# Layer 1: the previous tile's layer-norm and gate tail, and the z projection, moved later in the 48-step schedule, with new storage for the squares

A Trainium2 kernel in raw Bass, reviewed for correctness before it was run.

## The reference

~~~python
import numpy as np
import jax
import jax.numpy as jnp
def _softmax(x, axis=-1):
    return jax.nn.softmax(x, axis=axis)
def _gelu(x):
    return jax.nn.gelu(x, approximate=True)
def _silu(x):
    return jax.nn.silu(x)
def _sigmoid(x):
    return jax.nn.sigmoid(x)
def _layernorm(x, axis=-1, eps=1e-5):
    m = jnp.mean(x, axis=axis, keepdims=True)
    v = jnp.var(x, axis=axis, keepdims=True)
    return (x - m) / jnp.sqrt(v + eps)
def _scatter_add(tgt, idx, src, axis=0):
    return tgt.at[idx].add(src)
def _segment_sum(src, seg, n):
    return jax.ops.segment_sum(src, seg, n)
kernel_name = 'mk_conv_seq_d2_conv_nchw96_2a3662'
def setup_inputs(seed: int = 0):
    np.random.seed(seed)
    _w = jnp.asarray
    def _rec_inputs():
        import jax
        import jax.numpy as jnp
        _gk = jax.random.key(seed)
        x = 7.572e-06 + 1 * jax.random.normal(jax.random.fold_in(_gk, 1), (32, 96, 56, 56), jnp.float32)
        return x
    x = _rec_inputs()
    def _L0_conv_setup():
        import jax, jax.numpy as jnp
        import numpy as np
        LN_EPS = 1e-05
        key = jax.random.key(seed)
        ks = jax.random.split(key, 8)
        dim, B, H, W = (96, 32, 56, 56)
        return {'x': jax.random.normal(ks[0], (B, dim, H, W), jnp.float32), 'conv_w': jax.random.normal(ks[1], (dim, 1, 7, 7), jnp.float32) * 0.05, 'conv_b': jax.random.normal(ks[2], (dim,), jnp.float32) * 0.05, 'ln_g': jnp.ones((dim,), jnp.float32), 'ln_b': jnp.zeros((dim,), jnp.float32), 'w1': jax.random.normal(ks[3], (dim, 4 * dim), jnp.float32) * 0.05, 'b1': jax.random.normal(ks[4], (4 * dim,), jnp.float32) * 0.05, 'w2': jax.random.normal(ks[5], (4 * dim, dim), jnp.float32) * 0.05, 'b2': jax.random.normal(ks[6], (dim,), jnp.float32) * 0.05, 'layer_scale': jnp.ones((dim, 1, 1), jnp.float32)}
    _L0_conv_all = _L0_conv_setup()
    _L0_conv_in = {k: v for k, v in _L0_conv_all.items() if k in ('conv_w', 'conv_b', 'ln_g', 'ln_b', 'w1', 'b1', 'w2', 'b2', 'layer_scale', )}
    del _L0_conv_all
    def _L1_conv_setup():
        import jax, jax.numpy as jnp
        import numpy as np
        B, C, H, W = (4, 96, 64, 64)
        CS = 8
        DN = 2 * C
        N = 16
        K = 4
        DT_R = (C + 15) // 16
        EPS = 1e-05
        def _ln(x, g, b):
            m = x.mean(-1, keepdims=True)
            v = ((x - m) ** 2).mean(-1, keepdims=True)
            return (x - m) / jnp.sqrt(v + EPS) * g + b
        def _selective_scan(xs, delta, A, Bs, Cs, D):
            Bc, Kk, Dn, L = xs.shape
            uT = xs.transpose(3, 0, 1, 2)
            dT = delta.transpose(3, 0, 1, 2)
            BT = Bs.transpose(3, 0, 1, 2)
            CT = Cs.transpose(3, 0, 1, 2)
            def step(h, inp):
                u_l, d_l, B_l, C_l = inp
                dA = jnp.exp(d_l[..., None] * A)
                h = h * dA + (d_l * u_l)[..., None] * B_l[:, :, None, :]
                y = jnp.einsum('bkdn,bkn->bkd', h, C_l)
                return (h, y)
            h0 = jnp.zeros((Bc, Kk, Dn, A.shape[-1]), xs.dtype)
            _, ys = jax.lax.scan(step, h0, (uT, dT, BT, CT))
            ys = ys.transpose(1, 2, 3, 0)
            return ys + D[None, :, :, None] * xs
        def _ss2d(xh, in_proj_w, conv_w, conv_b, x_proj_w, dt_w, dt_b, A_logs, Ds, outnorm_g, outnorm_b, out_proj_w):
            Bc, Hc, Wc, _ = xh.shape
            L = Hc * Wc
            xz = xh @ in_proj_w
            xc, z = jnp.split(xz, 2, axis=-1)
            xc = xc.transpose(0, 3, 1, 2)
            xc = jax.lax.conv_general_dilated(xc, conv_w, (1, 1), ((1, 1), (1, 1)), feature_group_count=DN)
            xc = jax.nn.silu(xc + conv_b[None, :, None, None])
            x0 = xc.reshape(Bc, DN, L)
            x1 = xc.transpose(0, 1, 3, 2).reshape(Bc, DN, L)
            xs = jnp.stack([x0, x1, x0[:, :, ::-1], x1[:, :, ::-1]], axis=1)
            x_dbl = jnp.einsum('bkdl,kcd->bkcl', xs, x_proj_w)
            dts = x_dbl[:, :, :DT_R]
            Bs = x_dbl[:, :, DT_R:DT_R + N]
            Cs = x_dbl[:, :, DT_R + N:]
            dts = jnp.einsum('bkrl,kdr->bkdl', dts, dt_w)
            delta = jax.nn.softplus(dts + dt_b[None, :, :, None])
            A = -jnp.exp(A_logs).reshape(K, DN, N)
            ys = _selective_scan(xs, delta, A, Bs, Cs, Ds.reshape(K, DN))
            y0 = ys[:, 0]
            y1 = ys[:, 1].reshape(Bc, DN, Wc, Hc).transpose(0, 1, 3, 2).reshape(Bc, DN, L)
            y2 = ys[:, 2, :, ::-1]
            y3 = ys[:, 3, :, ::-1].reshape(Bc, DN, Wc, Hc).transpose(0, 1, 3, 2).reshape(Bc, DN, L)
            y = (y0 + y1 + y2 + y3).transpose(0, 2, 1)
            y = _ln(y, outnorm_g, outnorm_b).reshape(Bc, Hc, Wc, DN)
            y = y * jax.nn.silu(z)
            return y @ out_proj_w
        key = jax.random.key(seed)
        ks = jax.random.split(key, 12)
        s = 0.02
        inp = {'x': jax.random.normal(ks[0], (B, C, H, W), jnp.float32), 'gamma': jnp.ones((C,), jnp.float32), 'beta': jnp.zeros((C,), jnp.float32), 'alpha': jnp.float32(0.5), 'ln1_g': jnp.ones((C,), jnp.float32), 'ln1_b': jnp.zeros((C,), jnp.float32), 'in_proj_w': jax.random.normal(ks[1], (C, 2 * DN), jnp.float32) / np.sqrt(C), 'conv_w': jax.random.normal(ks[2], (DN, 1, 3, 3), jnp.float32) / 3.0, 'conv_b': jnp.zeros((DN,), jnp.float32), 'x_proj_w': jax.random.normal(ks[3], (K, DT_R + 2 * N, DN), jnp.float32) / np.sqrt(DN), 'dt_w': jax.random.normal(ks[4], (K, DN, DT_R), jnp.float32) * DT_R ** (-0.5), 'dt_b': jnp.full((K, DN), -4.6, jnp.float32) + s * jax.random.normal(ks[5], (K, DN), jnp.float32), 'A_logs': jnp.log(jnp.broadcast_to(jnp.arange(1, N + 1, dtype=jnp.float32), (K * DN, N))).copy(), 'Ds': jnp.ones((K * DN,), jnp.float32), 'outnorm_g': jnp.ones((DN,), jnp.float32), 'outnorm_b': jnp.zeros((DN,), jnp.float32), 'out_proj_w': jax.random.normal(ks[6], (DN, C), jnp.float32) / np.sqrt(DN)}
        return inp
    _L1_conv_all = _L1_conv_setup()
    _L1_conv_in = {k: v for k, v in _L1_conv_all.items() if k in ('gamma', 'beta', 'alpha', 'ln1_g', 'ln1_b', 'in_proj_w', 'conv_w', 'conv_b', 'x_proj_w', 'dt_w', 'dt_b', 'A_logs', 'Ds', 'outnorm_g', 'outnorm_b', 'out_proj_w', )}
    del _L1_conv_all
    return {
        "x": x,
        "L0_conv_conv_w": _L0_conv_in["conv_w"],
        "L0_conv_conv_b": _L0_conv_in["conv_b"],
        "L0_conv_ln_g": _L0_conv_in["ln_g"],
        "L0_conv_ln_b": _L0_conv_in["ln_b"],
        "L0_conv_w1": _L0_conv_in["w1"],
        "L0_conv_b1": _L0_conv_in["b1"],
        "L0_conv_w2": _L0_conv_in["w2"],
        "L0_conv_b2": _L0_conv_in["b2"],
        "L0_conv_layer_scale": _L0_conv_in["layer_scale"],
        "L1_conv_gamma": _L1_conv_in["gamma"],
        "L1_conv_beta": _L1_conv_in["beta"],
        "L1_conv_alpha": _L1_conv_in["alpha"],
        "L1_conv_ln1_g": _L1_conv_in["ln1_g"],
        "L1_conv_ln1_b": _L1_conv_in["ln1_b"],
        "L1_conv_in_proj_w": _L1_conv_in["in_proj_w"],
        "L1_conv_conv_w": _L1_conv_in["conv_w"],
        "L1_conv_conv_b": _L1_conv_in["conv_b"],
        "L1_conv_x_proj_w": _L1_conv_in["x_proj_w"],
        "L1_conv_dt_w": _L1_conv_in["dt_w"],
        "L1_conv_dt_b": _L1_conv_in["dt_b"],
        "L1_conv_A_logs": _L1_conv_in["A_logs"],
        "L1_conv_Ds": _L1_conv_in["Ds"],
        "L1_conv_outnorm_g": _L1_conv_in["outnorm_g"],
        "L1_conv_outnorm_b": _L1_conv_in["outnorm_b"],
        "L1_conv_out_proj_w": _L1_conv_in["out_proj_w"],
    }
def reference(x, L0_conv_conv_w, L0_conv_conv_b, L0_conv_ln_g, L0_conv_ln_b, L0_conv_w1, L0_conv_b1, L0_conv_w2, L0_conv_b2, L0_conv_layer_scale, L1_conv_gamma, L1_conv_beta, L1_conv_alpha, L1_conv_ln1_g, L1_conv_ln1_b, L1_conv_in_proj_w, L1_conv_conv_w, L1_conv_conv_b, L1_conv_x_proj_w, L1_conv_dt_w, L1_conv_dt_b, L1_conv_A_logs, L1_conv_Ds, L1_conv_outnorm_g, L1_conv_outnorm_b, L1_conv_out_proj_w):
    import jax
    import jax.numpy as jnp
    def _L0_conv_ref(x, conv_w, conv_b, ln_g, ln_b, w1, b1, w2, b2, layer_scale):
        import jax, jax.numpy as jnp
        import numpy as np
        LN_EPS = 1e-05
        dim = x.shape[1]
        h = jax.lax.conv_general_dilated(x, conv_w, window_strides=(1, 1), padding=((3, 3), (3, 3)), dimension_numbers=('NCHW', 'OIHW', 'NCHW'), feature_group_count=dim)
        h = h + conv_b[None, :, None, None]
        h = jnp.transpose(h, (0, 2, 3, 1))
        mu = jnp.mean(h, axis=-1, keepdims=True)
        var = jnp.var(h, axis=-1, keepdims=True)
        h = (h - mu) * jax.lax.rsqrt(var + LN_EPS) * ln_g + ln_b
        h = jax.nn.gelu(jnp.einsum('bhwc,cf->bhwf', h, w1) + b1, approximate=False)
        h = jnp.einsum('bhwf,fc->bhwc', h, w2) + b2
        h = jnp.transpose(h, (0, 3, 1, 2)) * layer_scale[None]
        return h + x
    def _L1_conv_ref(x, gamma, beta, alpha, ln1_g, ln1_b, in_proj_w, conv_w, conv_b, x_proj_w, dt_w, dt_b, A_logs, Ds, outnorm_g, outnorm_b, out_proj_w):
        import jax, jax.numpy as jnp
        import numpy as np
        B, C, H, W = (4, 96, 64, 64)
        CS = 8
        DN = 2 * C
        N = 16
        K = 4
        DT_R = (C + 15) // 16
        EPS = 1e-05
        def _ln(x, g, b):
            m = x.mean(-1, keepdims=True)
            v = ((x - m) ** 2).mean(-1, keepdims=True)
            return (x - m) / jnp.sqrt(v + EPS) * g + b
        def _selective_scan(xs, delta, A, Bs, Cs, D):
            Bc, Kk, Dn, L = xs.shape
            uT = xs.transpose(3, 0, 1, 2)
            dT = delta.transpose(3, 0, 1, 2)
            BT = Bs.transpose(3, 0, 1, 2)
            CT = Cs.transpose(3, 0, 1, 2)
            def step(h, inp):
                u_l, d_l, B_l, C_l = inp
                dA = jnp.exp(d_l[..., None] * A)
                h = h * dA + (d_l * u_l)[..., None] * B_l[:, :, None, :]
                y = jnp.einsum('bkdn,bkn->bkd', h, C_l)
                return (h, y)
            h0 = jnp.zeros((Bc, Kk, Dn, A.shape[-1]), xs.dtype)
            _, ys = jax.lax.scan(step, h0, (uT, dT, BT, CT))
            ys = ys.transpose(1, 2, 3, 0)
            return ys + D[None, :, :, None] * xs
        def _ss2d(xh, in_proj_w, conv_w, conv_b, x_proj_w, dt_w, dt_b, A_logs, Ds, outnorm_g, outnorm_b, out_proj_w):
            Bc, Hc, Wc, _ = xh.shape
            L = Hc * Wc
            xz = xh @ in_proj_w
            xc, z = jnp.split(xz, 2, axis=-1)
            xc = xc.transpose(0, 3, 1, 2)
            xc = jax.lax.conv_general_dilated(xc, conv_w, (1, 1), ((1, 1), (1, 1)), feature_group_count=DN)
            xc = jax.nn.silu(xc + conv_b[None, :, None, None])
            x0 = xc.reshape(Bc, DN, L)
            x1 = xc.transpose(0, 1, 3, 2).reshape(Bc, DN, L)
            xs = jnp.stack([x0, x1, x0[:, :, ::-1], x1[:, :, ::-1]], axis=1)
            x_dbl = jnp.einsum('bkdl,kcd->bkcl', xs, x_proj_w)
            dts = x_dbl[:, :, :DT_R]
            Bs = x_dbl[:, :, DT_R:DT_R + N]
            Cs = x_dbl[:, :, DT_R + N:]
            dts = jnp.einsum('bkrl,kdr->bkdl', dts, dt_w)
            delta = jax.nn.softplus(dts + dt_b[None, :, :, None])
            A = -jnp.exp(A_logs).reshape(K, DN, N)
            ys = _selective_scan(xs, delta, A, Bs, Cs, Ds.reshape(K, DN))
            y0 = ys[:, 0]
            y1 = ys[:, 1].reshape(Bc, DN, Wc, Hc).transpose(0, 1, 3, 2).reshape(Bc, DN, L)
            y2 = ys[:, 2, :, ::-1]
            y3 = ys[:, 3, :, ::-1].reshape(Bc, DN, Wc, Hc).transpose(0, 1, 3, 2).reshape(Bc, DN, L)
            y = (y0 + y1 + y2 + y3).transpose(0, 2, 1)
            y = _ln(y, outnorm_g, outnorm_b).reshape(Bc, Hc, Wc, DN)
            y = y * jax.nn.silu(z)
            return y @ out_proj_w
        Bb, Cc, Hh, Ww = x.shape
        mean = x.mean(axis=(2, 3), keepdims=True)
        var = ((x - mean) ** 2).mean(axis=(2, 3), keepdims=True)
        x_norm = (x - mean) / jnp.sqrt(var + EPS)
        x_norm = gamma[None, :, None, None] * x_norm + beta[None, :, None, None]
        x_act = jax.nn.silu(x_norm)
        hn, wn = (Hh // CS, Ww // CS)
        xc = x_act.reshape(Bb, Cc, hn, CS, wn, CS).transpose(0, 2, 4, 1, 3, 5)
        xc = xc.reshape(Bb * hn * wn, Cc, CS, CS)
        h = xc.transpose(0, 2, 3, 1)
        h = h + _ss2d(_ln(h, ln1_g, ln1_b), in_proj_w, conv_w, conv_b, x_proj_w, dt_w, dt_b, A_logs, Ds, outnorm_g, outnorm_b, out_proj_w)
        xv = h.transpose(0, 3, 1, 2)
        xv = xv.reshape(Bb, hn, wn, Cc, CS, CS).transpose(0, 3, 1, 4, 2, 5)
        xv = xv.reshape(Bb, Cc, Hh, Ww)
        return x + alpha * xv
    def _gn(v, G=32, eps=1e-5):
        B_, C_, H_, W_ = v.shape
        g = v.reshape(B_, G, C_ // G, H_, W_)
        m = jnp.mean(g, axis=(2, 3, 4), keepdims=True)
        s = jnp.var(g, axis=(2, 3, 4), keepdims=True)
        return ((g - m) / jnp.sqrt(s + eps)).reshape(v.shape)
    def _ln_c(v, eps=1e-6):
        m = jnp.mean(v, axis=1, keepdims=True)
        s = jnp.var(v, axis=1, keepdims=True)
        return (v - m) / jnp.sqrt(s + eps)
    def _ln_t(v, eps=1e-5):
        m = jnp.mean(v, axis=-1, keepdims=True)
        s = jnp.var(v, axis=-1, keepdims=True)
        return (v - m) / jnp.sqrt(s + eps)
    def _to_tokens(v):
        B_, C_, H_, W_ = v.shape
        return v.reshape(B_, C_, H_ * W_).transpose(0, 2, 1)
    def _from_tokens(t, like):
        B_, C_, H_, W_ = like.shape
        return t.transpose(0, 2, 1).reshape(B_, C_, H_, W_)
    x = _L0_conv_ref(x, L0_conv_conv_w, L0_conv_conv_b, L0_conv_ln_g, L0_conv_ln_b, L0_conv_w1, L0_conv_b1, L0_conv_w2, L0_conv_b2, L0_conv_layer_scale)
    x = _L1_conv_ref(x, L1_conv_gamma, L1_conv_beta, L1_conv_alpha, L1_conv_ln1_g, L1_conv_ln1_b, L1_conv_in_proj_w, L1_conv_conv_w, L1_conv_conv_b, L1_conv_x_proj_w, L1_conv_dt_w, L1_conv_dt_b, L1_conv_A_logs, L1_conv_Ds, L1_conv_outnorm_g, L1_conv_outnorm_b, L1_conv_out_proj_w)
    return x
_drawn_inputs = setup_inputs
def setup_inputs(seed=0):
    import zlib
    import numpy as np
    out = dict(_drawn_inputs(seed))
    spreads = {'L0_conv_ln_g': (1.0, 0.2),
     'L0_conv_ln_b': (0.0, 0.372),
     'L0_conv_layer_scale': (1.0, 0.2),
     'L1_conv_gamma': (1.0, 0.2),
     'L1_conv_beta': (0.0, 0.1),
     'L1_conv_ln1_g': (1.0, 0.2),
     'L1_conv_ln1_b': (0.0, 0.1),
     'L1_conv_conv_b': (0.0, 0.314),
     'L1_conv_Ds': (1.0, 0.6),
     'L1_conv_outnorm_g': (1.0, 0.2),
     'L1_conv_outnorm_b': (0.0, 0.337)}
    factors = {'L1_conv_x_proj_w': 7.966, 'L1_conv_dt_w': 8.0, 'L1_conv_dt_b': 8.0, 'L1_conv_A_logs': 8.0}
    for name, (base, spread) in spreads.items():
        noise = np.random.default_rng([zlib.crc32(name.encode()), seed]).standard_normal(out[name].shape)
        drawn = base * np.exp(spread * noise) if base else spread * noise
        out[name] = jnp.asarray(drawn.astype(out[name].dtype))
    for name, factor in factors.items():
        out[name] = (out[name] * factor).astype(out[name].dtype)
    return out
~~~

## The kernel before

This version passed the check below.

Parts that the change does not touch are left out, as marked.

~~~python
from contextlib import ExitStack
import concourse.bass as bass
from concourse import mybir
F32 = mybir.dt.float32
F32R = mybir.dt.float32r
ALU = mybir.AluOpType
ACT = mybir.ActivationFunctionType
C = 96
H = W = 56
PIX = H * W
ROWS = 8
RT = ROWS * W
NR = H // ROWS
STEPS = 2 * NR
HID = 4 * C
HC3 = HID // 128
TAPS = 7
HALF = TAPS // 2
PROWS = HALF + 1
PLOW = [0, TAPS - 1]
PCOLS = TAPS + len(PLOW)
XROWS = H + HALF
CS = 8
WPX = CS * CS
NWX = W // CS
WPI = (H // CS) * NWX
TW = 8
TOK = TW * WPX
DN = 2 * C
NS = 16
RK = 6
JB = 64
NJ = DN // JB
JC = 32
NJC = DN // JC
NG = 128 // JC
MG = NS // NG
WPS = TW // 2
STEP = WPS * MG * WPX
TQ = 64
NE = WPX // TQ
PHASE_J = [0, 1, 0, 1, 2, 3, 2, 3, 4, 5, 4, 5]
PHASE_H = [0, 0, 1, 1] * 3
LAST_STEP = [18, 22]
UPP = len(PHASE_J)
SPP = 2 * UPP
UNITS = 2 * UPP
STEPS1 = 2 * SPP
CD = (2, 2, 2, WPS, NG, MG, WPX)
INPUTS = 2 * NE * NG
LNEPS = 1e-5
ROOT_RESET = 2.0 ** 45
A_LEAST = 1e-20
SP_B = (0.28829348, 0.93149294)
SP_P = (0.26548769, 0.45459964)
NSLOT = 6
SCRATCH = 2048
# ... lines 58 to 63 left out
def layer0(nc, x, conv_w, conv_b, ln_g, ln_b, w1, b1, w2, b2, layer_scale, gamma, beta, alpha, act_d, base_d):
    NB = x.shape[0]
    ctx = ExitStack()
    with ctx:
        def sb(name, shape, dt=F32):
            return ctx.enter_context(nc.sbuf_tensor(name, shape, dt))
        def ps(name, shape):
            return ctx.enter_context(nc.psum_tensor(name, shape, F32))
        def sem(name):
            return ctx.enter_context(nc.semaphore(name))
# ... lines 74 to 137 left out
        LOADS = (3 * PROWS + 1) * 16
        WLOADS = (3 * PROWS + 3 * HALF * len(PLOW) + 12) * 16
        with nc.Block() as block:
# ... lines 141 to 160 left out
            def _(pool):
# ... lines 162 to 199 left out
                for par in range(2):
                    pool.wait_ge(stored[par], NB // 2 * 32)
            @block.tensor
            def _(pe):
                pe.wait_ge(w_built, 2)
                for k in range(HC3):
                    last = nc.tensor.matmul(hid_p[k][:, 0:1], w1_s[:, 128 * k:128 * k + 128], vec[:, 2:3],
                                            start=True, stop=True)
                last.then_inc(bias_p, 1)
# ... lines 209 to 211 left out
                def conv(par, r, part):
                    third = -(-len(taps) // 3)
                    for tap in taps[third * part:third * part + third]:
# ... lines 215 to 217 left out
                        for cb in range(3):
                            src = shifted[:, par, cb, (ROWS * r + down) * W:(ROWS * r + down) * W + RT]
                            dst = conv_p[32 * cb:32 * cb + 32, 0:RT].rearrange("p (i j) -> p i j", j=W)
                            last = nc.tensor.matmul(
                                dst[:, :, lo:hi], cw[:, cb * PCOLS + w, :],
                                src.rearrange("p (i j) -> p i j", j=W)[:, :, lo + e:hi + e],
                                start=tap == taps[0], stop=tap == taps[-1])
                    return last
                def normalise_1(n):
                    pe.wait_ge(h_done, n + 1)
                    nc.tensor.matmul(cen_p[:, 0:RT], center[:], h_sb[:], start=True, stop=True).then_inc(cen_done, 1)
                def normalise_2(n):
                    pe.wait_ge(sq_done, n + 1)
                    nc.tensor.matmul(var_p[:, 0:RT], mean[:], sq[:], start=True, stop=True).then_inc(var_done, 1)
                def conv_ahead(i, s, part, last):
                    if s >= STEPS:
# ... lines 234 to 241 left out
                def body(i, last=False):
                    for s in range(STEPS):
# ... lines 244 to 246 left out
                        for k in range(HC3):
                            nc.tensor.matmul(hid_p[k][:, 0:RT], w1g[:, 128 * k:128 * k + 128], xn[:],
                                             start=True, stop=True).then_inc(up_done, 1)
                        if more:
# ... lines 251 to 255 left out
                        for k in range(HC3):
                            pe.wait_ge(gelu_done, n * HC3 + k + 1)
                            done = nc.tensor.matmul(out_p[:, 0:RT], w2_s[:, k, :], hid[:, k, :],
                                                    start=k == 0, stop=k == HC3 - 1)
                        done.then_inc(down_done, 1)
# ... lines 261 to 272 left out
            def _(act):
                act.wait_ge(loaded_w, WLOADS)
                act.wait_ge(consts, 10)
                def squares(n):
                    act.wait_ge(cen_done, n + 1)
                    nc.scalar.activation(sq[:], cen_p[:, 0:RT], ACT.Square).then_inc(sq_done, 1)
                def deviation(n):
                    nc.scalar.preload_act_table_set("natural_log_exp_and_others")
                    act.wait_ge(var_done, n + 1)
                    nc.scalar.activation(lnv[:], var_p[:, 0:RT], ACT.Ln, bias=eps[:, 0:1]).then_inc(lnv_done, 1)
# ... lines 283 to 327 left out
            def _(dve):
# ... lines 329 to 349 left out
                CUT = 14
# ... lines 351 to 426 left out
                            normalise(i * STEPS + s + 1)
                        if more:
                            conv_below(*ahead, every[CUT:])
                        if not first and s % NR == 0:
                            dve.wait_ge(stored[s // NR], i * 32)
                        add_image(i, s // NR, s % NR)
                        if more:
                            add_below(*ahead)
                        if s == 0 and not first:
                            finish(i - 1, 1)
                        if s == NR:
                            finish(i, 0)
                conv_below(0, 0, every)
                add_below(0, 0)
                conv_below(0, 1, every)
                normalise(0)
                add_below(0, 1)
                body(0, first=True)
                if NB // 2 > 2:
                    with dve.Fori(1, NB // 2 - 1, 1) as i:
                        body(i)
                body(NB // 2 - 1, last=True)
                finish(NB // 2 - 1, 1)
ROW_ONE, ROW_B, ROW_C = RK, 16, 32
N_WLOADS = 4 + 4 + 3 + 1 + 4 * 2 + 2 * 2 * NJ * 5
N_CONSTS = 34 + 128 // TQ
PARTS = [(2 * JB, 0), (JB, 2 * JB)]
PP = [("d01", 0), ("cen", 1), ("m02", 0), ("var", 1), ("s10", 0), ("yf1", -1), ("d02", 0), ("m10", 0),
      ("ymean", -1), ("xin0", 1), ("s11", 0), ("d10", 0), ("m11", 0), ("xin1", 1), ("yvar", -1), ("s12", 0),
      ("d11", 0), ("cv0", 1), ("m12", 0), ("cv1", 1), ("d12", 0), ("xd0", 1), ("s00", 1), ("yout", -1),
      ("m00", 1), ("z0", 1), ("z1", 1), ("s01", 1), ("d00", 1), ("m01", 1), ("xd1", 1), ("yf0", 0), ("s02", 1)]
S_CEN, S_VAR, S_NORM = 1, 3, 5
S_YF, S_YMEAN, S_TAKEN, S_YSQ, S_YVAR, S_SCALED, S_AFFINE, S_GATED, S_YOUT, S_OUT = (
    {46: (0, 0), 6: (-1, 1)}, 9, 11, 12, 18, 20, [21, 22], 24, 34, 36)
S_XIN, S_CONV, S_SILU, S_XD, S_Z = [11, 16], [21, 24], 27, [31, 44], [37, 39]
CHAINS = [(5, 1, 0), (12, 1, 1), (19, 1, 2), (33, 0, 0), (40, 0, 1), (47, 0, 2)]
DUT = {13: (0, 1, 0), 20: (0, 1, 1), 27: (0, 1, 2), 41: (1, 0, 0), 0: (0, 0, 1), 7: (0, 0, 2)}
L_LOG, L_SUM, L_U = 1, 3, 5
S_BT = {10: 1, 35: 0}
BUILD = {19: (0, 0), 20: (0, 2), 21: (0, 1), 22: (0, 3), 24: (1, 0), 25: (1, 2), 26: (1, 1), 27: (1, 3)}
S_YE = [11, 13, 19, 21, 27, 29]
AHEAD, LAG = 4, 5
TURNS = 8
def layer1(nc, ln_g, ln_b, in_w, conv_w, conv_b, xproj_w, dt_w, dt_b, A_logs, Ds, on_g, on_b, out_w, alpha,
           act_d, base_d, cd, out, NT):
    ctx = ExitStack()
    with ctx:
        def sb(name, shape, dt=F32):
            return ctx.enter_context(nc.sbuf_tensor(name, shape, dt))
        def ps(name, shape):
            return ctx.enter_context(nc.psum_tensor(name, shape, F32))
        def sem(name):
            return ctx.enter_context(nc.semaphore(name))
        ident = sb("ident", [128, 128])
        mask = sb("mask", [128, JC])
        mask_q = sb("mask_q", [128, TQ])
        pick_b = sb("pick_b", [128, 2 * NS])
        dt_l = sb("dt_l", [128, 2, NJ, 128])
        xp_l = sb("xp_l", [128, 2, NJ, 128])
        in_g = sb("in_g", [C, 4 * C])
        center = sb("center1", [C, C])
        mean = sb("mean1", [C, C])
        mean_y = sb("mean_y", [128, 128])
        out_l = sb("out_l", [128, 2, C])
        eye3 = sb("eye3", [C, 32])
        cw_t = sb("cw_t1", [C, 2 * NJ, 3])
# ... lines 493 to 512 left out
        sq = sb("sq1", [128, TOK])
        ye1 = sb("ye1", [128, 4, TOK])
        xi = ye1[:, 0:2, :]
        pre = ye1[:, 0:3, :]
        xs = sb("xs", [C, 2 * NJ, TOK])
        u = sb("u", [128, NJ, TOK])
# ... lines 519 to 529 left out
        state = sb("state", [128, NSLOT, TW, MG * WPX])
        ye0 = sb("ye0", [128, NJC, TOK])
        yf = sb("yf", [128, 2, TOK])
        zi = sb("zi", [128, 2, TOK])
        z = sb("z", [128, 2, TOK])
        dlx = nc.dram_tensor("dlx", (2, NJ, 128, TOK), F32, kind="Internal").ap()
# ... lines 536 to 552 left out
        (bt_ready, dg_done, dbu_ready, da_done, scan_done, hc_done, ysum_done, ye_done) = [
            sem(n + "_1") for n in "bt_ready dg_done dbu_ready da_done scan_done hc_done ysum_done ye_done".split()]
        (ysq_done, yln_done, yrs_done, yaff_done, g_done, base_in, stored) = [
            sem(n + "_1") for n in "ysq_done yln_done yrs_done yaff_done g_done base_in stored".split()]
        SHIFTS = 9 * 16
        DUPS = NG * 16
        CDS = 2 * 2 * 16
        CCS = NG * 16
        STORES = TW * 16
# ... lines 562 to 565 left out
        def uses_before(b, name):
            at = [n for n, _ in PP].index(name)
            ahead = sum(off == 1 for _, off in PP)
            if isinstance(b, int) and b <= 0:
                if b < 0:
                    return sum(off == 1 for _, off in PP[:at])
                return ahead + sum(off >= 0 for _, off in PP[:at])
            start = ahead + sum(off >= 0 for _, off in PP)
            if isinstance(b, int) and b == NT - 1:
                return start + (b - 1) * len(PP) + sum(off <= 0 for _, off in PP[:at])
            if isinstance(b, int) and b == NT:
                whole = start + (NT - 2) * len(PP) + sum(off <= 0 for _, off in PP)
                return whole + sum(off < 0 for _, off in PP[:at])
            return b * len(PP) + (start - len(PP) + at)
        def tile_of(b, name):
            return b + dict(PP)[name]
        def turned_by(T, f, j):
            name = f"d{f}{j}"
            return uses_before(T - dict(PP)[name], name)
        def summed_by(T, f, j):
            name = f"m{f}{j}"
            return uses_before(T - dict(PP)[name], name)
        def unit(p):
            f, of_phase = p // SPP, p % SPP // 2
# ... lines 590 to 598 left out
        def chains_at(b, p, lag):
            due = []
            for first, f, j in CHAINS:
                T = b + 1 - f - (first + lag) // STEPS1
# ... lines 603 to 607 left out
        with nc.Block() as block:
            @block.sync
            def _(sp):
# ... lines 611 to 649 left out
                def load_base(b):
                    T = b - 1
                    if has(b + 1):
                        sp.wait_ge(pp_ready, uses_before(b, "cen") + 1)
                    else:
                        sp.wait_ge(stored, T * STORES)
                    src = base_d[:, bass.ds(T * TOK, TOK)]
                    sp.dma_start(res[:], src).then_inc(base_in, 16)
                def store(b):
                    T = b - 1
                    view = out.rearrange("b c (y i) (x j) -> b y x c i j", i=CS, j=CS)
                    places = []
                    for w in range(TW):
# ... lines 663 to 667 left out
                        else:
                            places.append(view[bass.ds(img, 1), bass.ds(y, 1), bass.ds(xx, 1)].rearrange(
                                "b y x c i j -> (b y x c) i j"))
                    sp.wait_ge(pp_read, uses_before(b, "yout") + 1)
                    for w, dst in enumerate(places):
                        sp.dma_start(dst, res[:, w * WPX:w * WPX + WPX].rearrange("c (i j) -> c i j", j=CS)
                                     ).then_inc(stored, 16)
                def shift_rows(b):
                    sp.wait_ge(pp_read, uses_before(b, "xin1") + 1)
                    for dy in range(3):
                        a, c = max(0, 1 - dy), CS - max(0, dy - 1)
# ... lines 679 to 709 left out
                def body(b):
# ... lines 711 to 731 left out
                    if has(b + 2):
                        if has(b - 1):
                            sp.wait_ge(stored, b * STORES)
                        else:
                            sp.wait_ge(pp_ready, uses_before(b, "cen") + 1)
                        load_act(b + 2)
                    if has(b + 1):
# ... lines 739 to 750 left out
            def _(pool):
# ... lines 752 to 754 left out
                n = 0
                for buf, v in ((dt_l, 0.0), (xp_l, 0.0), (center, -1.0 / C), (mean, 1.0 / C), (mean_y, 1.0 / DN),
                               (eye3, 0.0), (ident, 0.0), (mask, 0.0), (mask_q, 0.0), (pick_b, 0.0), (one_row, 0.0), (eps1, LNEPS),
                               (ones, 1.0), (resets, ROOT_RESET), (minus, 0.0), (xs, 0.0), (yf, 0.0),
                               (zi, 0.0)):
                    nc.gpsimd.memset(buf[:], v).then_inc(consts, 1)
# ... lines 761 to 818 left out
                def gate(T):
                    pool.wait_ge(yaff_done, T * 2 + 2)
                    pool.wait_ge(z_done, T + 1)
                    nc.gpsimd.tensor_tensor(yf[:], yf[:], z[:], ALU.mult).then_inc(g_done, 1)
                def body(b):
                    for p in range(STEPS1):
# ... lines 825 to 837 left out
                body(NT)
            @block.tensor
            def _(pe):
                pe.wait_ge(wl, N_WLOADS * 16)
                pe.wait_ge(consts, N_CONSTS)
                pe.wait_ge(wfold, 2)
                for m in range(2):
                    nc.tensor.matmul(pp[0:C, m:m + 1], in_l[:, C * m:C * m + C], lng[:, 1:2], start=True, stop=True)
                for part, (rows, first) in enumerate(PARTS):
                    last = nc.tensor.matmul(pp[0:rows, 2 + part:3 + part], in_l[:, DN + first:DN + first + rows],
                                            lng[:, 1:2], start=True, stop=True)
                last.then_inc(wbias, 1)
                pe.wait_ge(wbiased, 3)
                def inputs(T, p, e):
# ... lines 852 to 861 left out
                    for k in range(2):
                        for v in range(2):
                            its = slice(JB * v + TQ * e, JB * v + TQ * e + TQ)
                            for g in range(NG):
                                dst = dbu[p % 2][JC * g:JC * g + JC, TOK * v + 256 * k:TOK * v + 256 * k + 256].rearrange(
                                    "p (m t) -> p m t", t=WPX)
                                col = 128 * (2 * k + s) + JB * h + JC * (J % 2)
                                last = nc.tensor.matmul(dst[:, :, TQ * e:TQ * e + TQ], du_t[its, j, col:col + JC],
                                                        dg[its, h, 2 * k + s, MG * TQ * g:MG * TQ * g + MG * TQ].rearrange(
                                                            "p (m t) -> p m t", t=TQ), start=True, stop=True)
# ... lines 872 to 875 left out
                def sum_states(T, p):
# ... lines 877 to 882 left out
                    for m in range(MG):
                        src = state[:, slot, WPS * s:WPS * s + WPS, m * WPX:m * WPX + WPX].rearrange(
                            "p (v k) t -> p k v t", k=2)
                        dst = halves(bank[JC * m:JC * m + JC, :])[:, :, at:at + 128].rearrange("p k (v t) -> p k v t", t=WPX)
                        last = nc.tensor.matmul(dst, mask[:], src[:, ::-1, ::-1, ::-1] if h else src,
                                                start=h == 0 and s == 0, stop=h == 1 and s == 1)
                    if f == 0 and h == 0 and s == 1:
                        for m in range(MG):
                            its = slice(128 * m, 128 * m + 128)
                            last = nc.tensor.matmul(bank[JC * m:JC * m + JC, its],
                                                    skip_l[:, J // 2, JC * (J % 2):JC * (J % 2) + JC],
                                                    u[0:JB, J // 2, its], start=False, stop=False)
                    last.then_inc(ysum_done, 1)
                def b_columns(T, f):
# ... lines 897 to 900 left out
                    for blk in range(4):
                        last = nc.tensor.matmul(b_t[:, 2 * NS * blk:2 * NS * blk + 2 * NS], block_of(xd[:, f, :], blk),
                                                pick_b[:], start=True, stop=True)
                    last.then_inc(bt_ready, 1)
# ... lines 905 to 908 left out
                def center_x(b):
                    T = b + 1
                    free_bank(b, "cen")
                    pe.wait_ge(act_in, T * 16 + 16)
                    nc.tensor.matmul(pp[0:C, :], center[:], xa[:], start=True, stop=True).then_inc(pp_ready, 1)
                def var_x(b):
                    free_bank(b, "var")
                    nc.tensor.matmul(pp[0:C, :], mean[:], sq[0:C, :], start=True, stop=True).then_inc(pp_ready, 1)
                def x_in(b, m):
                    free_bank(b, f"xin{m}")
                    nc.tensor.matmul(pp[0:C, :], in_g[:, C * m:C * m + C], xc[:], start=True,
                                     stop=True).then_inc(pp_ready, 1)
                def conv(b, part):
                    T = b + 1
                    free_bank(b, f"cv{part}")
                    pe.wait_ge(shifts, T * SHIFTS + SHIFTS)
                    for d in (1, 0, 2):
                        a, c = max(0, 1 - d), CS - max(0, d - 1)
                        for q in range(4 - 2 * part):
                            cb = 4 * part + q
                            last = nc.tensor.matmul(windows(pp[32 * q:32 * q + 32, :])[:, :, :, a:c], cw[:, 3 * cb + d, :],
                                                    windows(xs[:, 2 * (cb % 3) + cb // 3, :])[:, :, :, a + d - 1:c + d - 1],
                                                    start=d == 1, stop=d == 2)
                    last.then_inc(pp_ready, 1)
                def x_dbl(b, f):
                    free_bank(b, f"xd{f}")
                    pe.wait_ge(u_done, b + 2)
                    for j in range(NJ):
                        last = nc.tensor.matmul(pp[:], xp_l[0:JB, f, j, :], u[0:JB, j, :], start=j == 0, stop=j == NJ - 1)
                    last.then_inc(pp_ready, 1)
                def gate_in(b, part):
                    rows, channel = PARTS[part]
                    free_bank(b, f"z{part}")
                    nc.tensor.matmul(pp[0:rows, :], in_g[:, DN + channel:DN + channel + rows], xc[:],
                                     start=True, stop=True).then_inc(pp_ready, 1)
                def steps_of(b, f, j):
                    free_bank(b, f"s{f}{j}")
                    nc.tensor.matmul(pp[:], dt_l[:, f, j, :], xd[:, f, :], start=True, stop=True).then_inc(pp_ready, 1)
                def exponent(b, T, f, j):
                    free_bank(b, f"m{f}{j}")
                    pe.wait_ge(sp_act, chain(T, f, j) + 1)
                    for i, part in enumerate((sp_a, sp_w, sp_v)):
                        last = nc.tensor.matmul(pp[:], minus[:, i, :], part[:], start=i == 0, stop=i == 2)
                    last.then_inc(pp_ready, 1)
                def inputs_turned(b, T, f, j):
                    free_bank(b, f"d{f}{j}")
                    pe.wait_ge(hd_done, chain(T, f, j) + 1)
                    for blk in range(4):
                        last = nc.tensor.transpose(pp[:, 128 * blk:128 * blk + 128], block_of(dd[:, 1, :], blk), ident[:])
                    last.then_inc(pp_ready, 1)
                def y_whole(b, T, part):
                    free_bank(b, f"yf{part}")
                    pe.wait_ge(ye_done, T * (2 * NJC) + 10 + 2 * part)
                    for i, J in enumerate((4, 5) if part else (0, 1, 2, 3)):
                        by_column = ye1[:, J - 2 if part else J, :]
                        nc.tensor.matmul(pp[JC * i:JC * i + JC, :], mask[:], ye0[:, J, :], start=True, stop=False)
                        last = nc.tensor.matmul(pp[JC * i:JC * i + JC, :], mask[:], by_column, start=False, stop=True)
                    last.then_inc(pp_ready, 1)
                def y_mean(b):
                    free_bank(b, "ymean")
                    for part, (rows, _) in enumerate(PARTS):
                        last = nc.tensor.matmul(pp[:], mean_y[0:rows, :], yf[0:rows, part, :], start=part == 0, stop=part == 1)
                    last.then_inc(pp_ready, 1)
                def y_var(b):
                    free_bank(b, "yvar")
                    pe.wait_ge(ysq_done, b)
                    for part, (rows, _) in enumerate(PARTS):
                        last = nc.tensor.matmul(pp[:], mean_y[0:rows, :], ye0[0:rows, 4 + part, :], start=part == 0,
                                                stop=part == 1)
                    last.then_inc(pp_ready, 1)
                def y_out(b):
                    free_bank(b, "yout")
                    pe.wait_ge(g_done, b)
                    for part, (rows, _) in enumerate(PARTS):
                        last = nc.tensor.matmul(pp[0:C, :], out_l[0:rows, part, :], yf[0:rows, part, :], start=part == 0,
                                                stop=part == 1)
                    last.then_inc(pp_ready, 1)
                def front(b, p):
                    if has(b + 1):
                        if p == S_CEN:
                            center_x(b)
                        if p == S_VAR:
                            var_x(b)
                        if p in S_XIN:
                            x_in(b, S_XIN.index(p))
                        if p in S_CONV:
                            conv(b, S_CONV.index(p))
                        if p in S_XD:
                            x_dbl(b, S_XD.index(p))
                        if p in S_Z:
                            gate_in(b, S_Z.index(p))
                    if has(b - 1):
                        if p == S_YMEAN:
                            y_mean(b)
                        if p == S_YVAR:
# ... lines 1004 to 1046 left out
            def _(act):
                act.wait_ge(wl, N_WLOADS * 16)
                act.wait_ge(consts, N_CONSTS)
                nc.scalar.preload_act_table_set("natural_log_exp_and_others")
                nc.scalar.activation(a_neg[:], a_neg[:], ACT.Exp).then_inc(a_exp_done, 1)
                act.wait_ge(wbias, 1)
# ... lines 1053 to 1059 left out
                def decays(T, p):
                    f, J, h, slot, s = unit(p)
                    U = p // 2
# ... lines 1063 to 1071 left out
                def squares(b):
                    act.wait_ge(pp_ready, uses_before(b, "cen") + 1)
                    nc.scalar.activation(xc[:], pp[0:C, :], ACT.Copy)
                    nc.scalar.activation(sq[0:C, :], pp[0:C, :], ACT.Square).then_inc(pp_read, 1)
                def x_scale(b):
                    act.wait_ge(pp_ready, uses_before(b, "var") + 1)
                    nc.scalar.activation(sq[0:C, :], pp[0:C, :], ACT.Ln, bias=eps1[0:C, 0:1]).then_inc(ln_done, 1)
                    act.wait_ge(ln_done, b + 2)
# ... lines 1080 to 1092 left out
                def conv_silu(b):
                    act.wait_ge(pp_read, uses_before(b, "cv1") + 1)
                    if has(b) and later(b + 1):
                        act.wait_ge(hd_done, chain(b, 1, NJ - 1) + 1)
                        act.wait_ge(ysum_done, (b * UNITS + PHASE_J.index(NJC - 1)) * 2 + 2)
                    nc.scalar.activation(u[:], pre, ACT.Silu).then_inc(u_done, 1)
                def gate_silu(b):
                    act.wait_ge(pp_read, uses_before(b - 1, "z1") + 1)
                    if later(b):
                        act.wait_ge(g_done, b)
# ... lines 1103 to 1130 left out
                    act.wait_ge(sp_exp, chain(T, f, j) + 1)
                    nc.scalar.activation(sp_w[:], sp_y[:], ACT.Ln, scale=SP_B[0], bias=ones[:, 0:1])
                    nc.scalar.activation(sp_v[:], sp_y[:], ACT.Ln, scale=SP_B[1], bias=ones[:, 0:1]).then_inc(sp_act, 1)
                def small_part(b, T, f, j):
                    act.wait_ge(pp_ready, uses_before(b, f"m{f}{j}") + 1)
                    nc.scalar.activation(sp_y[:], pp[:], ACT.Exp).then_inc(pp_read, 1)
                def inputs_turned(b, T, f, j):
                    phase = T * 2 + f
                    act.wait_ge(pp_ready, uses_before(b, f"d{f}{j}") + 1)
                    if later(phase):
                        act.wait_ge(dbu_ready, phase * (SPP * INPUTS) + (8 * j + 8 - SPP) * INPUTS)
                    nc.scalar.activation(du_t[:, j, :], pp[:], ACT.Copy).then_inc(pp_read, 1)
                def y_bank(T, f, J):
                    act.wait_ge(ysum_done, T * STEPS1 + SPP * f + 2 * (UPP - PHASE_J[::-1].index(J)))
                    if f == 1 and J == 0 and has(T + 1):
                        act.wait_ge(shifts, (T + 2) * SHIFTS)
                    if f == 0:
                        nc.scalar.activation(ye0[:, J, :], yb[J % 2][:], ACT.Copy).then_inc(ye_done, 1)
                    else:
                        nc.scalar.activation(windows(ye1[:, J if J < 4 else J - 2, :]), turned(yb[J % 2][:]),
                                             ACT.Copy).then_inc(ye_done, 1)
                def y_whole(b, part):
                    rows, _ = PARTS[part]
                    act.wait_ge(pp_ready, uses_before(b, f"yf{part}") + 1)
                    nc.scalar.activation(yf[0:rows, part, :], pp[0:rows, :], ACT.Copy).then_inc(pp_read, 1)
                def y_squares(b):
                    act.wait_ge(pp_read, uses_before(b, "ymean") + 1)
                    nc.scalar.activation(ye0[:, 4:6, :], yf[:], ACT.Square).then_inc(ysq_done, 1)
                def y_scale(b):
                    act.wait_ge(pp_ready, uses_before(b, "yvar") + 1)
                    nc.scalar.activation(sq[:], pp[:], ACT.Ln, bias=eps1[:, 0:1]).then_inc(yln_done, 1)
                    act.wait_ge(yln_done, b)
                    nc.scalar.activation(pp[:], sq[:], ACT.Exp, scale=-0.5).then_inc(yrs_done, 1)
                def y_affine(b, part):
                    rows, _ = PARTS[part]
                    act.wait_ge(pp_read, uses_before(b, "yvar") + 1)
                    nc.scalar.activation(yf[0:rows, part, :], yf[0:rows, part, :], ACT.Identity,
                                         scale=og[0:rows, part:part + 1], bias=ob[0:rows, part:part + 1]).then_inc(yaff_done, 1)
                def body(b):
                    for p in range(STEPS1):
                        if p < STEPS1 - AHEAD and has(b):
                            decays(b, p + AHEAD)
                        if p >= STEPS1 - AHEAD and has(b + 1):
                            decays(b + 1, p + AHEAD - STEPS1)
                        if p in S_YF:
                            back, part = S_YF[p]
                            if has(b + back):
                                y_whole(b, part)
                        if has(b - 1) and p == S_YVAR:
                            y_scale(b)
                        if has(b + 1):
                            if p == S_CEN:
                                squares(b)
                            if p == S_VAR:
                                x_scale(b)
                            if p in S_XIN:
                                x_in(b, S_XIN.index(p))
                            if p in S_CONV:
                                conv_out(b, S_CONV.index(p))
                            if p in S_XD:
                                xd_out(b, S_XD.index(p))
                            if p in S_Z:
                                gate_in(b, S_Z.index(p))
                        for _, f, j in chains_at(b, p, 0):
                            softplus(b, f, j)
                        for T, f, j in chains_at(b, p, L_SUM):
                            small_part(b, T, f, j)
                        if p in DUT:
                            ahead, f, j = DUT[p]
                            if has(b + ahead):
                                inputs_turned(b, b + ahead, f, j)
                        for f in range(2):
                            for J, due in enumerate(S_YE):
                                T = b - (due + SPP * f) // STEPS1
                                if (due + SPP * f) % STEPS1 == p and has(T):
                                    y_bank(T, f, J)
                        for T, f, j in chains_at(b, p, L_LOG):
                            logarithms(T, f, j)
                        if has(b - 1):
                            if p == S_YSQ:
                                y_squares(b)
                            if p in S_AFFINE:
                                y_affine(b, S_AFFINE.index(p))
                        if p == S_SILU:
                            if has(b + 1):
                                conv_silu(b)
                            if has(b):
                                gate_silu(b)
                            nc.scalar.preload_act_table_set("natural_log_exp_and_others")
                body(-1)
                body(0)
                with act.Fori(1, NT - 1, 1) as b:
                    body(b)
                body(NT - 1)
                body(NT)
            @block.vector
            def _(dve):
                dve.wait_ge(wl, N_WLOADS * 16)
                dve.wait_ge(consts, N_CONSTS)
                nc.vector.tensor_scalar(in_g[:], in_l, lng[:, 0:1], None, ALU.mult)
                nc.vector.tensor_tensor(cw[:], eye3[:].unsqueeze(1).broadcast_to([C, 6 * NJ, 32]),
                                        cw_t[:].rearrange("p b x -> p (b x)").unsqueeze(2).broadcast_to([C, 6 * NJ, 32]),
                                        ALU.mult)
                nc.vector.tensor_reduce(dsum[:], dsk[:].rearrange("p k j -> p j k"), mybir.AxisListType.X, ALU.add).then_inc(wfold, 1)
                dve.wait_ge(wfold, 1)
                nc.vector.tensor_tensor(skip_l[:], ident[0:JB, 0:JB].unsqueeze(1).broadcast_to([JB, NJ, JB]),
                                        dsum[:].unsqueeze(2).broadcast_to([JB, NJ, JB]), ALU.mult).then_inc(wfold, 1)
                dve.wait_ge(a_exp_done, 1)
                nc.vector.tensor_scalar(a_neg[:], a_neg[:], A_LEAST, -1.0, ALU.max, ALU.mult).then_inc(a_built, 1)
                def diagonals(T, f, h, blk):
                    phase = T * 2 + f
                    dve.wait_ge(bt_ready, phase + 1)
                    if later(phase):
                        dve.wait_ge(dbu_ready, phase * (SPP * INPUTS) + (LAST_STEP[h] + blk % 2 + 1 - SPP) * INPUTS)
                    col = 2 * NS * blk + NS * h
# ... lines 1246 to 1258 left out
                def take_mean(b):
                    dve.wait_ge(pp_ready, uses_before(b, "ymean") + 1)
                    for part, (rows, _) in enumerate(PARTS):
                        last = nc.vector.tensor_tensor(yf[0:rows, part, :], yf[0:rows, part, :], pp[0:rows, :], ALU.subtract)
                    last.then_inc(pp_read, 1)
                def scale_y(b):
                    dve.wait_ge(yrs_done, b)
                    for part, (rows, _) in enumerate(PARTS):
                        last = nc.vector.tensor_tensor(yf[0:rows, part, :], yf[0:rows, part, :], pp[0:rows, :], ALU.mult)
                    last.then_inc(pp_read, 1)
                def output(b):
                    dve.wait_ge(pp_ready, uses_before(b, "yout") + 1)
                    dve.wait_ge(base_in, b * 16)
                    nc.vector.scalar_tensor_tensor(res[:], pp[0:C, :], alp[:, 0:1], res[:], ALU.mult,
                                                   ALU.add).then_inc(pp_read, 1)
                def body(b):
                    for p in range(STEPS1):
                        for first, f in ((0, 1), (SPP, 0), (-SPP, 1)):
                            if p - first in BUILD:
                                T = b + 1 if first == SPP else b
# ... lines 1279 to 1302 left out
def program(nc, ap, out):
    NB = out.shape[0]
    act_d = nc.dram_tensor("act_d", (C, NB * PIX), F32, kind="Internal").ap()
    base_d = nc.dram_tensor("base_d", (C, NB * PIX), F32, kind="Internal").ap()
# ... lines 1307 to 1309 left out
    cd = nc.dram_tensor("cd", CD, F32, kind="Internal").ap()
    layer1(nc, *[ap["L1_conv_" + n] for n in _L1], alpha, act_d, base_d, cd, out, NB * PIX // TOK)
def kernel(**inputs):
# ... lines 1313 to 1317 left out
    for name, value in inputs.items():
# ... lines 1319 to 1322 left out
        ap[name] = nc.dram_tensor("in_" + name, a.shape, mybir.dt.from_np(a.dtype), kind="ExternalInput").ap()
    out = nc.dram_tensor("out_0", arrays["in_x"].shape, F32, kind="ExternalOutput").ap()
# ... lines 1325 to 1327 left out
~~~

## The change

The shared PSUM bank `pp` is used 33 times per tile in the fixed order of `PP`. The change moves the previous tile's output tail (`yf1`, `ymean`, `yvar`, affine, gate, `yout`) from steps 6–36 to steps 18–40. The next tile's z projection moves to steps 42 and 45, and the gate's Silu gets its own step, `S_ZSILU = 37`. With the tail later, the squares would collide with fresh sums in `ye0[:, 4:6]`, so they go into planes 2 and 3 of `ye1`, which are idle between `conv_silu` and the second-direction sums. The aim is to spread the work on `pp` and on the engines more evenly without changing any arithmetic.

~~~diff
--- before.py
+++ after.py
@@ -450,19 +450,20 @@
 ROW_ONE, ROW_B, ROW_C = RK, 16, 32
 N_WLOADS = 4 + 4 + 3 + 1 + 4 * 2 + 2 * 2 * NJ * 5
 N_CONSTS = 34 + 128 // TQ
 PARTS = [(2 * JB, 0), (JB, 2 * JB)]
-PP = [("d01", 0), ("cen", 1), ("m02", 0), ("var", 1), ("s10", 0), ("yf1", -1), ("d02", 0), ("m10", 0),
-      ("ymean", -1), ("xin0", 1), ("s11", 0), ("d10", 0), ("m11", 0), ("xin1", 1), ("yvar", -1), ("s12", 0),
-      ("d11", 0), ("cv0", 1), ("m12", 0), ("cv1", 1), ("d12", 0), ("xd0", 1), ("s00", 1), ("yout", -1),
-      ("m00", 1), ("z0", 1), ("z1", 1), ("s01", 1), ("d00", 1), ("m01", 1), ("xd1", 1), ("yf0", 0), ("s02", 1)]
+PP = [("d01", 0), ("cen", 1), ("m02", 0), ("var", 1), ("s10", 0), ("d02", 0), ("m10", 0), ("xin0", 1),
+      ("s11", 0), ("d10", 0), ("m11", 0), ("xin1", 1), ("yf1", -1), ("s12", 0), ("d11", 0), ("cv0", 1),
+      ("m12", 0), ("cv1", 1), ("ymean", -1), ("d12", 0), ("yvar", -1), ("xd0", 1), ("s00", 1), ("m00", 1),
+      ("yout", -1), ("s01", 1), ("d00", 1), ("z0", 1), ("m01", 1), ("xd1", 1), ("z1", 1), ("yf0", 0), ("s02", 1)]
 S_CEN, S_VAR, S_NORM = 1, 3, 5
 S_YF, S_YMEAN, S_TAKEN, S_YSQ, S_YVAR, S_SCALED, S_AFFINE, S_GATED, S_YOUT, S_OUT = (
-    {46: (0, 0), 6: (-1, 1)}, 9, 11, 12, 18, 20, [21, 22], 24, 34, 36)
-S_XIN, S_CONV, S_SILU, S_XD, S_Z = [11, 16], [21, 24], 27, [31, 44], [37, 39]
+    {46: (0, 0), 18: (-1, 1)}, 25, 27, 28, 30, 32, [33, 34], 35, 38, 40)
+S_XIN, S_CONV, S_SILU, S_XD, S_Z = [11, 16], [21, 24], 27, [32, 44], [42, 45]
 CHAINS = [(5, 1, 0), (12, 1, 1), (19, 1, 2), (33, 0, 0), (40, 0, 1), (47, 0, 2)]
 DUT = {13: (0, 1, 0), 20: (0, 1, 1), 27: (0, 1, 2), 41: (1, 0, 0), 0: (0, 0, 1), 7: (0, 0, 2)}
 L_LOG, L_SUM, L_U = 1, 3, 5
+S_ZSILU = 37
 S_BT = {10: 1, 35: 0}
 BUILD = {19: (0, 0), 20: (0, 2), 21: (0, 1), 22: (0, 3), 24: (1, 0), 25: (1, 2), 26: (1, 1), 27: (1, 3)}
 S_YE = [11, 13, 19, 21, 27, 29]
 AHEAD, LAG = 4, 5
@@ -972,9 +973,9 @@
                 def y_var(b):
                     free_bank(b, "yvar")
                     pe.wait_ge(ysq_done, b)
                     for part, (rows, _) in enumerate(PARTS):
-                        last = nc.tensor.matmul(pp[:], mean_y[0:rows, :], ye0[0:rows, 4 + part, :], start=part == 0,
+                        last = nc.tensor.matmul(pp[:], mean_y[0:rows, :], ye1[0:rows, 2 + part, :], start=part == 0,
                                                 stop=part == 1)
                     last.then_inc(pp_ready, 1)
                 def y_out(b):
                     free_bank(b, "yout")
@@ -1154,9 +1155,9 @@
                     act.wait_ge(pp_ready, uses_before(b, f"yf{part}") + 1)
                     nc.scalar.activation(yf[0:rows, part, :], pp[0:rows, :], ACT.Copy).then_inc(pp_read, 1)
                 def y_squares(b):
                     act.wait_ge(pp_read, uses_before(b, "ymean") + 1)
-                    nc.scalar.activation(ye0[:, 4:6, :], yf[:], ACT.Square).then_inc(ysq_done, 1)
+                    nc.scalar.activation(ye1[:, 2:4, :], yf[:], ACT.Square).then_inc(ysq_done, 1)
                 def y_scale(b):
                     act.wait_ge(pp_ready, uses_before(b, "yvar") + 1)
                     nc.scalar.activation(sq[:], pp[:], ACT.Ln, bias=eps1[:, 0:1]).then_inc(yln_done, 1)
                     act.wait_ge(yln_done, b)
@@ -1213,10 +1214,11 @@
                                 y_affine(b, S_AFFINE.index(p))
                         if p == S_SILU:
                             if has(b + 1):
                                 conv_silu(b)
-                            if has(b):
-                                gate_silu(b)
+                            nc.scalar.preload_act_table_set("natural_log_exp_and_others")
+                        if p == S_ZSILU and has(b):
+                            gate_silu(b)
                             nc.scalar.preload_act_table_set("natural_log_exp_and_others")
                 body(-1)
                 body(0)
                 with act.Fori(1, NT - 1, 1) as b:
~~~

## The check

The check is the build for the chip, then a run in the instruction-level simulator with its race detector on. The run must end, and the outputs must be finite and agree with the reference within bounds. The ways it can end:

A. it passes
B. a data race: two accesses to the same memory (SBUF, PSUM or DRAM) that nothing orders, a PSUM bank conflict among them
C. a semaphore race: a wait that different increments can meet, or an increment or clear that is not ordered with a wait and can change what the wait sees
D. deadlock or hang: instructions wait on each other for ever, whether the build finds the cycle, the simulator stops, or the run times out
E. NaN or inf turns up in an output or on the way
F. wrong values: finite, but they differ from the reference by more than the check allows
G. a read of memory that was never written or still holds another tile's data, or an access out of bounds
H. the build refuses the kernel: no space, an operand or instruction that the hardware rules do not allow, or a check of the builder such as low-precision accumulation
I. the chip stops the program with an error

## The review, before the run

**Order of `pp` (deadlock).** Each use waits for an exact count from `uses_before`, so `PP` must match the PE's issue order. Taken from the tables, the new steps are:
- d01 0, cen 1, m02 2, var 3, s10 5, d02 7, m10 8
- xin0 11, s11 12, d10 13, m11 15, xin1 16, yf1 18, s12 19
- d11 20, cv0 21, m12 22, cv1 24, ymean 25, d12 27, yvar 30
- xd0 32, s00 33, m00 36, yout 38, s01 40, d00 41, z0 42
- m01 43, xd1 44, z1 45, yf0 46, s02 47

That is 33 distinct steps in exactly the order of `PP`. The offsets are unchanged.

**Symbolic counts.** For a loop variable, `uses_before(b-1, name)` at b=1 is exact only if all four offset −1 uses precede `name`. `gate_silu` asks for z1 (index 30). The last such use, `yout`, is at index 24, so that count is exact. `m00` (index 23) now precedes `yout`, so a shifted `summed_by` would be one short. The visible chain arithmetic never shifts it: (33+5)//48 = 0 gives T = b+1, hence `uses_before(b, "m00")`. Callers in left-out lines cannot be checked.

**Cross-engine waits.** DVE releases `pp` at 27, 32 and 40; the PE next needs it at 27 (d12), 32 (xd0) and 40 (s01). Formerly the PE's s12 at step 19 waited for DVE step 20, which is tighter. Affine at 33/34 follows `scale_y` at 32. The gate at 35 follows affine. `gate_silu` at 37 waits for `g_done >= b`, and `yout` follows at 38. No backward wait is visible. The SP's order is partly hidden: `store(b)` now releases at 40 instead of 36. The next visible deadline is the decays of tile b+1 at ACT step 44, so there is no cycle unless the SP serves an early need after the store.

**`ye1` planes 2 and 3.** These are the new shared storage.
- Tile b−1 sums J=4,5 arrive at steps 3 and 5. The PE reads them for yf1 at 18. `x_in` touches only planes 0 and 1 at 11 and 16.
- `conv_out` fills plane 2 at 24 after `pp_ready` of cv1, which the PE raises after yf1.
- `conv_silu` reads `pre` (planes 0–2) at 27. `y_squares` writes planes 2–3 at 28, on the same in-order engine.
- `y_var` reads at 30 after `pe.wait_ge(ysq_done, b)`. ACT's `y_scale` waits for that use's `pp_ready`, so the y_bank writes at 43 and 45 come after it.

The read at 27 and the write at 28 have no semaphore path between them: `ymean` does not depend on `u_done`. This is write-after-read on one engine, not read-after-write, so program order should suffice. It deserves the least trust.

**`ye0` planes 4 and 5.** yf1 reads tile b−1's values at 18. y_bank rewrites them at 27 and 29, after ACT's own wait in `y_whole` at 18. `ye_done >= T*12+12` may see a larger count, which is harmless.

**`yf`, `z`, `zi`, `xc`, `res`.**
- `yf`: `yout` reads it at 38; `y_whole` overwrites part 0 at 46 behind a later `pp_ready`.
- `z`: the `g_done` wait guards the overwrite.
- `zi`: read at 37, rewritten at 42 and 45.
- `xc`: z1 at 45 reads it; `squares` in the next body waits for a later PE use.
- `res`: guarded through `stored`, `act_in` and cen as before.

**Counts in the end bodies.** The first and last bodies filter by offset. `ysq_done`, `yrs_done` and `g_done` all reach b in body b.

**Tables and numerics.** Both Silu sites are followed by a preload of the log/exp set. Shapes agree: `[128, 2, TOK]` into `ye1[:, 2:4, :]`, read as `2 + part`. The unused rows of `yf` stay zero. No value changes.

Chances: A 0.82, B 0.07, C 0.01, D 0.05, E 0.01, F 0.02, G 0.01, H 0.01, I 0.00.
Forecast: A.

## The result

The version failed with a data race.

~~~text
RaceCondition: Single-core race (core 0)
WRITE(ye1) without proper synchronization with prior op READ(ye1) which is Activation instruction #1983, but this WRITE is only synchronized with Activation instructions through #1974.
Prior Instruction I-24713 : ACT Activation wait:S[ysum_done_1]>=R[Activation_tmp_24694] out=[dt.float32@u_set:[[1536, 128], [1, 1536]]] in=[dt.float32@ye1_set:[[2048, 128], [1, 1536]], 0, 1, 0] func=ActivationFunctionType.Silu  update:S[u_done_1]++1
Current Instruction I-24728 : ACT Activation wait:S[pp_read]>=R[Activation_tmp_24725] out=[dt.float32@ye1_set+1024:[[2048, 128], [1, 1024]]] in=[dt.float32@yf_set:[[1024, 128], [1, 1024]], 0, 1, 0] func=ActivationFunctionType.Square  update:S[ysq_done_1]++1
~~~

## The repair

A later version passed the same check. Against the failing version:

~~~diff
--- before.py
+++ after.py
@@ -1150,18 +1150,20 @@
                     else:
                         nc.scalar.activation(windows(ye1[:, J if J < 4 else J - 2, :]), turned(yb[J % 2][:]),
                                              ACT.Copy).then_inc(ye_done, 1)
                 def y_whole(b, part):
                     rows, _ = PARTS[part]
                     act.wait_ge(pp_ready, uses_before(b, f"yf{part}") + 1)
                     nc.scalar.activation(yf[0:rows, part, :], pp[0:rows, :], ACT.Copy).then_inc(pp_read, 1)
                 def y_squares(b):
                     act.wait_ge(pp_read, uses_before(b, "ymean") + 1)
+                    if has(b + 1):
+                        act.wait_ge(u_done, b + 2)
                     nc.scalar.activation(ye1[:, 2:4, :], yf[:], ACT.Square).then_inc(ysq_done, 1)
                 def y_scale(b):
                     act.wait_ge(pp_ready, uses_before(b, "yvar") + 1)
                     nc.scalar.activation(sq[:], pp[:], ACT.Ln, bias=eps1[:, 0:1]).then_inc(yln_done, 1)
                     act.wait_ge(yln_done, b)
                     nc.scalar.activation(pp[:], sq[:], ACT.Exp, scale=-0.5).then_inc(yrs_done, 1)
                 def y_affine(b, part):
                     rows, _ = PARTS[part]
                     act.wait_ge(pp_read, uses_before(b, "yvar") + 1)
~~~

## Why

**The two accesses.** Both run on ScalarE in one pass of its `body(b)`. `conv_silu`, at `S_SILU` = 27, reads `pre`, which is `ye1[:, 0:3, :]`. `y_squares`, at `S_YSQ` = 28, now writes `ye1[:, 2:4, :]`.

With `TOK` = 8 × 64 = 512, the read covers elements 0 to 1535 of each partition and the write covers 1024 to 2047. They share plane 2, elements 1024 to 1535. The tool shows the same spans: `in=[dt.float32@ye1_set:[[2048, 128], [1, 1536]]` and `out=[dt.float32@ye1_set+1024:[[2048, 128], [1, 1024]]`.

**What orders them.** `y_squares` waits only with `act.wait_ge(pp_read, uses_before(b, "ymean") + 1)`. The path back from that wait is:
- DVE's `take_mean` raises this count, after waiting for `pp_ready` of `ymean`.
- PE's `y_mean` issues after `free_bank(b, "ymean")`. The `pp` use before it is `cv1`, so this leads to the release of `cv1`.
- ACT's body calls `conv_out` for that use, at step 24.

The path therefore reaches back to ScalarE work that precedes `conv_silu`. The Silu's own increment is `.then_inc(u_done, 1)`. The visible waiter on it is PE's `x_dbl`, first at step 32, too late for step 28.

This agrees with the message: the Silu is Activation instruction #1983, and the write is "only synchronized with Activation instructions through #1974". The detector does not accept program order on one engine as ordering here. Both waits in the message compare against registers, which fits the `Fori` body. The message does not name the trip.

**Why the version before passed.** There the squares went to `ye0[:, 4:6, :]` at step 12, which `conv_silu` does not touch. The new storage creates the overlap. The new step places the write before any wait that the Silu's completion feeds.

**The repair.** It adds two lines to `y_squares`: `if has(b + 1):` and `act.wait_ge(u_done, b + 2)`.
- The count is right. `conv_silu` runs once per body from `body(-1)`, so the Silu of body b is increment b + 2. PE's `x_dbl` uses the same number.
- The guard is right. A body without `has(b + 1)` calls no `conv_silu`, so that body has no read of `pre` to wait for.
- The wait cannot deadlock. The increment comes from an earlier instruction of the same queue, and the Silu's inputs do not depend on the squares.

This is a real ordering, not a silenced check: the write cannot start until the Silu that reads plane 2 has completed. Nothing else in the repair changes. The reordered `PP`, the new step tables, `S_ZSILU` and the read `ye1[0:rows, 2 + part, :]` in `y_var` all stay in the version that passes, so none of them needed changing once the wait was added.

**Not settled.** The left-out lines include `conv_out`, `free_bank` and most of `decays`, so which instruction #1974 is cannot be counted out. The cost of the added wait is not shown.

## On a chip

Nothing shown establishes harm on a chip. The Trainium skill, "ScalarE: Activation LUTs", says that back-to-back ACTIVATEs overlap by about 93 ns, so issue order alone does not prove that the Silu has finished. But "VectorE: DVE Perf Modes" reports stale values between instructions for read-after-write cases, and here a later write would have to overtake an earlier instruction's reads on a queue that the pages call strict FIFO, with at least the `decays` of step 28 issued in between.

## The review in hindsight

The review found the exact pair, the plane and the missing path: "The read at 27 and the write at 28 have no semaphore path between them: `ymean` does not depend on `u_done`." It called this the place of least trust, yet gave B 0.07 and forecast A.

The step that went wrong is "This is write-after-read on one engine, not read-after-write, so program order should suffice." That was assumed, and no line of the code closes it.

The code pointed the other way. In `y_scale`, the `Ln` reads `pp` and writes `sq`; the `Exp` then reads `sq` and writes `pp`. Between them stands `act.wait_ge(yln_done, b)`, a wait of ScalarE on its own increment that covers both hazards.

A pure write-after-read on `sp_y` is ordered too. `logarithms` reads it and raises `sp_act`, PE's `exponent` waits for `sp_act`, and `small_part` rewrites `sp_y` only after that `pp_ready`. The new write is a same-engine reuse with no such path in the lines shown.

The checks of the `pp` order, the planes of `ye0` and the end bodies are consistent with the later version, which kept those parts and passed.

## What to carry to other kernels

When a change moves a scratch buffer onto storage that another instruction of the same engine reads, work out the overlap in elements and look for a semaphore path from the reader's completion to the new write. This checker flagged a write-after-read on one engine's queue, so program order alone does not close the suspicion. Follow the writer's wait, and each wait on that engine between the reader and the writer, back engine by engine: if the last increment they reach on that engine was issued before the reader, suspect that the pair is unordered. The repair here was a wait on the reader's own increment.
